# A change to a kernel

A Trainium2 kernel in raw Bass. Each change is traced through the code before it is run; then its result is given, and at the end why.

## The inputs

From the reference program:

~~~python
kernel_name = 'mk_macaron_d1_jaxref_r4_37a46c'
_drawn_inputs = setup_inputs
def setup_inputs(seed: int=0):
    np.random.seed(seed)
    _w = jnp.asarray
    def _L0_attn_setup():
        import jax, jax.numpy as jnp
        import numpy as np
        H = 16
        def _split_heads(t):
            B, N, D = t.shape
            return t.reshape(B, N, H, D // H).transpose(0, 2, 1, 3)
        key = jax.random.key(seed)
        ks = jax.random.split(key, 9)
        B, N, D = (4, 1024, 256)
        mk = lambda k, shape: jax.random.normal(k, shape, dtype=jnp.float32) * 0.02
        return {'x': jax.random.normal(ks[0], (B, N, D), dtype=jnp.float32), 'Wq': mk(ks[1], (D, D)), 'bq': mk(ks[2], (D,)), 'Wk': mk(ks[3], (D, D)), 'bk': mk(ks[4], (D,)), 'Wv': mk(ks[5], (D, D)), 'bv': mk(ks[6], (D,)), 'Wo': mk(ks[7], (D, D)), 'bo': mk(ks[8], (D,))}
    _L0_attn_in = _L0_attn_setup()
    def _L0_ffn_setup():
        import jax, jax.numpy as jnp
        import numpy as np
        E = 8
        K = 2
        CF = 1.25
        key = jax.random.key(seed)
        kx, kr, kg, ku, kd = jax.random.split(key, 5)
        D, F = (256, 1024)
        x = jax.random.normal(kx, (4, 512, D), dtype=jnp.float32)
        router_w = 0.02 * jax.random.normal(kr, (E, D), dtype=jnp.float32)
        wg = jax.random.normal(kg, (E, D, F), dtype=jnp.float32) / np.sqrt(D)
        wu = jax.random.normal(ku, (E, D, F), dtype=jnp.float32) / np.sqrt(D)
        wd = jax.random.normal(kd, (E, F, D), dtype=jnp.float32) / np.sqrt(F)
        return {'x': x, 'router_w': router_w, 'wg': wg, 'wu': wu, 'wd': wd}
    _L0_ffn_in = _L0_ffn_setup()
    _d = {'L0_attn_x': _L0_attn_in['x'], 'L0_attn_Wq': _L0_attn_in['Wq'], 'L0_attn_bq': _L0_attn_in['bq'], 'L0_attn_Wk': _L0_attn_in['Wk'], 'L0_attn_bk': _L0_attn_in['bk'], 'L0_attn_Wv': _L0_attn_in['Wv'], 'L0_attn_bv': _L0_attn_in['bv'], 'L0_attn_Wo': _L0_attn_in['Wo'], 'L0_attn_bo': _L0_attn_in['bo'], 'L0_ffn_router_w': _L0_ffn_in['router_w'], 'L0_ffn_wg': _L0_ffn_in['wg'], 'L0_ffn_wu': _L0_ffn_in['wu'], 'L0_ffn_wd': _L0_ffn_in['wd']}
    _x0 = _d['L0_attn_x']
    _d['L0_attn_x'] = jax.random.normal(jax.random.fold_in(jax.random.key(seed), 1), (4, 2048, 256), dtype=_x0.dtype)
    del _x0
    return _d
def setup_inputs(seed=0):
    import zlib
    import numpy as np
    out = dict(_drawn_inputs(seed))
    spreads = {}
    factors = {'L0_attn_Wq': 26.057,
     'L0_attn_bq': 200.0,
     'L0_attn_Wv': 8.0,
     'L0_attn_bv': 5.917,
     'L0_attn_Wo': 6.276}
    for name, (base, spread) in spreads.items():
        noise = np.random.default_rng([zlib.crc32(name.encode()), seed]).standard_normal(out[name].shape)
        drawn = base * np.exp(spread * noise) if base else spread * noise
        out[name] = jnp.asarray(drawn.astype(out[name].dtype))
    for name, factor in factors.items():
        out[name] = (out[name] * factor).astype(out[name].dtype)
    return out
~~~

## The kernel

This version passes the check below. Parts that the changes do not touch are left out, as marked.

~~~python
import concourse.bass as bass
from concourse import mybir
from contextlib import ExitStack
from collections import namedtuple
def macaron_block(nc, x, wq, bq, wv, bv, wo, bo, router_w, wg, wu, wd, out):
    f32, f16, b16, i32, u32, i16 = (mybir.dt.float32, mybir.dt.float16, mybir.dt.bfloat16,
                               mybir.dt.int32, mybir.dt.uint32, mybir.dt.int16)
    ALU, ACT, AX = mybir.AluOpType, mybir.ActivationFunctionType, mybir.AxisListType
    add, sub, mult = ALU.add, ALU.subtract, ALU.mult
    P = 128
    B, SEQ, D = x.shape
    N = B * SEQ
    E, _, F = wg.shape
    C = int(1.25 * N / E)
    NT = N // P
    KD = D // P
    FT = F // P
    H = 16
    DH = D // H
    HS = float((DH ** 0.5) ** -0.25)
    QTOP = 2.0 ** 14
    BT = SEQ // P
    QUADS = BT // 4
    ST = C // P
    CH = 4
# ... lines 26 to 31 stand in the diff
    TC = NT // G4
    LT = 8
    LP = NT // LT
    EPS = 1e-5
    XSCALE = 2.0 ** 10
    WTOP = 13
    LOOP_STEPS = 56
    HSHIFT = 2.0 ** -39
    ROUNDS = 5
    RADIX = 8
    HALF_BITS = 15
    LOWS = 1 << HALF_BITS
    CUTS = RADIX - 1
    BY_DVE = 5
    NEVER = float(1 << 20)
    ONE = 1 << 23
    ROUND = 1.5 * 2.0 ** 23
    HALF = (P - 1) / 2
    xf = x.rearrange("b n d -> (b n) d")
    of = out.rearrange("b n d -> (b n) d")
    x_v = xf.rearrange("(t p) d -> p t d", p=P)
    o_v = of.rearrange("(t p) d -> p t d", p=P)
    ctx = ExitStack()
    with ctx:
        def sb(name, shape, dt):
            return ctx.enter_context(nc.sbuf_tensor(name, shape, dt))
        def sem(name):
            return ctx.enter_context(nc.semaphore(name))
        bank = [ctx.enter_context(nc.psum_tensor(f"bank{i}", [P, 512], f32)) for i in range(8)]
        RW = D + E
        rows_d = nc.dram_tensor("rows_d", [N, RW], f32, kind="Internal").ap()
        x1_d = nc.dram_tensor("x1_d", [N, D], f32, kind="Internal").ap()
        rows_v = rows_d[:, 0:D].rearrange("(t p) c -> p t c", p=P)
        weights_v = rows_d[:, D:RW].rearrange("(c g p) w -> p g c w", p=P, g=G4)
        x1_v = x1_d.rearrange("(t p) d -> p t d", p=P)
        xs = sb("xs", [P, NT, D], f32)
        flat = xs[:, :, :].rearrange("p t d -> p (t d)")
        hcols = FT * C
        hid = flat[:, 0:hcols].bitcast(f16).rearrange("p (a f c) -> p a f c", a=2, f=FT)
        stage = flat[:, hcols:hcols + ST * D].rearrange("p (s d) -> p s d", s=ST)
# ... lines 72 to 88 left out
        slot_b = sb("slot_b", [P, ST], f32)
# ... lines 90 to 124 left out
        hot_b = sb("hot_b", [P, 2, LT, ST], b16)
        hot_v = sb("hot_v", [P, 2, LT, 2, ST], b16)
        id_next = sb("id_next", [P, ST], u32)
        id_cur = sb("id_cur", [P, ST], u32)
        w_next = sb("w_next", [P, ST], f32)
        w_tmp = sb("w_tmp", [P, ST], f32)
        w_fac = sb("w_fac", [P, ST], f32)
# ... lines 132 to 137 left out
        wdn = sb("w16_d", [P, 2, FT, D], f16)
# ... lines 139 to 142 left out
        gat_w = sb("gat", [P, ST, RW], f32)
        gat = gat_w[:, :, :].rearrange("p s c -> p (s c)").bitcast(f16).rearrange("p (s c) -> p s c", s=ST)
        xT = sb("xT", [P, 2 * KD, C], f16)
# ... lines 146 to 149 left out
        act_s = unit_buf[:, 0:2 * CW].rearrange("p (b c) -> p b c", b=2)
        h32 = unit_buf[:, 2 * CW:(2 + HB) * CW].rearrange("p (b c) -> p b c", b=HB)
# ... lines 152 to 165 left out
        qb = gat[:, :, :].rearrange("p s c -> p (s c)")[:, 0:4 * G4 * D].bitcast(f32).rearrange(
            "p (b t d) -> p b t d", b=2, t=G4)
        ekb = xT[:, :, :].rearrange("p k c -> p (k c)")[:, 0:4 * G4 * D].bitcast(f32).rearrange(
# ... lines 169 to 184 left out
        s_const = sem("constants_ready")
        s_rwld = sem("router_loaded")
        s_boot = sem("boot_steps_dve")
        s_boota = sem("boot_steps_act")
        s_bootpe = sem("boot_steps_pe")
        s_gstep = sem("pool_const_steps")
        s_bootx = sem("boot_scale_steps")
        s_passed = sem("waits_passed")
        s_atw = sem("attention_loaded")
        def ffn_sems(p):
            names = ("loaded kept stat_ready rstd_ready xn_ready hi_ready lo_ready stored0 stored1 turned turned_ok cent_ready "
                     "logit_ready logit_out dstep ex_ready w_ready wt_turned masked signed parts_ready counted cuts_ready ranked "
                     "offset_ready slots_ready back_turned hot_a_ready hot_b_ready hot_v_ready piece_used ids_ready "
                     "raw_g raw_u raw_d amax_ready amax_all scales_ready gu_hi gu_lo d_hi d_lo cur_ready "
                     "g_ready u_ready s_ready h32_ready hhi_ready h_ready d_ready d_out landed added "
                     "wfac_ready").split()
            first = E * "ab".index(p)
            scaled = "ab".index(p)
            only_first = ("loaded", "amax_ready", "amax_all")
            return namedtuple("FfnSems", names + ["first", "scaled"])(
                *(None if scaled and n in only_first else sem(f"{n}_{p}") for n in names), first, scaled)
        class Chain:
            def __init__(self, eng, sm):
                self.eng, self.sm, self.base, self.n = eng, sm, 0, 0
            def mark(self, ins):
                self.n += 1
                return ins.then_inc(self.sm, 1)
            def wait(self):
                self.eng.wait_ge(self.sm, self.base + self.n)
            def step(self, ins):
                self.mark(ins)
                self.wait()
            def enter(self, i, per):
                self.start, self.per = self.base + self.n, per
                self.base, self.n = self.start + i * per, 0
# ... lines 220 to 227 stand in the diff
        at = namedtuple("AttentionSems", at_names)(*(sem(f"at_{n}") for n in at_names))
        x1_first = sem("at_x1_first")
        xt_in = [sem(f"at_rows_turned{r}") for r in range(2)]
        qt_in = [sem(f"at_queries_turned{r}") for r in range(2)]
        block = ctx.enter_context(nc.Block())
        bank16 = [b[:, :].bitcast(f16) for b in bank]
        def settle(eng):
            eng.sem_inc(s_passed, 1)
        def scales(ch, v, a, s, inv):
            ch.step(v.tensor_scalar_max(s, a, 2.0 ** -20))
            ch.step(v.tensor_scalar(s.bitcast(i32), s.bitcast(i32), 0x7F800000, None, ALU.bitwise_and))
            ch.step(v.tensor_scalar(s.bitcast(i32), s.bitcast(i32), -1.0, float((254 + WTOP) * ONE), mult, add))
            ch.step(v.tensor_scalar(inv.bitcast(i32), s.bitcast(i32), -1.0, float(254 * ONE), mult, add))
        def raw_src(n):
            pick = (lambda w: w[n:n + 1, :, :]) if isinstance(n, int) else (lambda w: w[bass.ds(n, 1), :, :])
            return [pick(wg).rearrange("o (k p) f -> p (o k) f", p=P),
                    pick(wu).rearrange("o (k p) f -> p (o k) f", p=P),
                    pick(wd).rearrange("o (j p) d -> p (o j) d", p=P)]
        raw_dst = [raw[0].rearrange("p (k f) -> p k f", k=KD),
                   raw[1].rearrange("p (k f) -> p k f", k=KD),
                   raw[2].rearrange("p (j d) -> p j d", j=FT)]
        def halves(m, h):
            if m < 2:
                r = raw_dst[m][:, :, h * F // 2:(h + 1) * F // 2]
                w = wgu[m][:, :, :, h * F // 2:(h + 1) * F // 2]
            else:
                r = raw_dst[2][:, h * FT // 2:(h + 1) * FT // 2, :]
                w = wdn[:, :, h * FT // 2:(h + 1) * FT // 2, :]
            return r, w[:, 0], w[:, 1]
        def bc(ap, axis, n):
            ap = ap.unsqueeze(axis)
            shape = list(ap.shape)
            shape[axis] = n
            return ap.to_broadcast(shape)
        def col(ap, i, n=1):
            return ap[:, i:i + n] if isinstance(i, int) else ap[:, bass.ds(i, n)]
# ... lines 264 to 266 left out
        def tiles(ap, t, n):
            return ap[:, t:t + n] if isinstance(t, int) else ap[:, bass.ds(t, n)]
# ... lines 269 to 304 left out
        def _(pool):
# ... lines 306 to 308 left out
            for m in (ident, ident16):
                gs.mark(pool.affine_select(out=m[:, :], in_=m[:, :], compare_op=ALU.not_equal, fill=1.0, base=0,
                                           pattern=[[-1, P]], channel_multiplier=1))
            for S in sems:
                for sm, n in ((S.stored0, 16), (S.stored1, 16), (S.turned_ok, 2), (S.lo_ready, 2), (S.logit_out, 1),
                              (S.s_ready, 2), (S.h32_ready, 2), (S.h_ready, HB), (S.d_out, 2), (S.d_ready, 1),
                              (S.piece_used, 2)):
                    pool.sem_inc(sm, n)
            pool.sem_inc(at.x2, 2)
            small = dict(allow_small_or_imprecise_dtypes=True)
            gs.mark(pool.iota(edesc[:, :], [[-1, E]], base=E, channel_multiplier=0, **small))
            gs.step(pool.memset(mhalf[:, :], -0.5))
            gs.mark(pool.iota(slot_a[:, :, :], [[1, P], [0, LT]], base=0, channel_multiplier=0, **small))
            gs.mark(pool.iota(slot_b[:, :], [[P, ST]], base=P, channel_multiplier=0, **small))
            gs.mark(pool.iota(val[:, :, 0], [[1, NT]], base=1, channel_multiplier=0, **small))
            gs.mark(pool.iota(val[:, :, 1], [[0, NT]], base=0, channel_multiplier=1, **small))
            gs.mark(pool.memset(ones_sq[:, :], 1.0))
            for r in range(ROUNDS):
                gs.mark(pool.iota(cuts_at[:, r, 0:CUTS], [[RADIX ** (ROUNDS - 1 - r), CUTS]],
                                  base=RADIX ** (ROUNDS - 1 - r), channel_multiplier=0, **small))
            gs.step(pool.memset(cuts_at[:, :, CUTS:], 0.0))
            gs.mark(pool.tensor_scalar(cuts_at[:, :, BY_DVE:CUTS], cuts_at[:, :, BY_DVE:CUTS], 0.5, None, sub))
            pool.wait_ge(s_boot, 2)
            for k in range(CUTS):
                gs.mark(pool.tensor_scalar(enough[:, k, :], sel8[:, :], float(C) - (0 if k < BY_DVE else N / 2) - NEVER,
                                           NEVER, mult, add))
            for m, weight in enumerate((1.0, -0.5)):
                gs.mark(pool.tensor_scalar(sel16[:, m, :], sel8[:, :], weight, None, mult))
            gs.step(pool.affine_select(out=before_e[:, :], in_=same_e[:, :], compare_op=ALU.is_gt, fill=0.0, base=0,
                                       pattern=[[1, P]], channel_multiplier=-1))
            pool.sem_inc(s_const, 1)
            def list_piece(S, n, i):
                r, at = i % 2, slice(i * LT, (i + 1) * LT)
                pool.wait_ge(S.hot_b_ready, LP * n + i + 1)
                pool.tensor_tensor(hot_v[:, r], bc(hot_b[:, r], 2, 2), bc(val[:, at, :], 3, ST), mult).then_inc(S.hot_v_ready, 1)
# ... lines 344 to 354 stand in the diff
                        list_piece(S, e + 1, i)
                    gather(S, e + 1)
                for s in range(ST):
                    pool.wait_ge(S.d_out, ST * e + s + 1 + 2)
                    settle(pool)
                    pool.indirect_dma_start(
                        out=dst, out_offset=bass.IndirectOffsetOnAxis(ap=id_cur[:, s:s + 1], axis=0),
                        in_=stage[:, s, :], in_offset=None, bounds_check=N - 1, compute_op=add).then_inc(S.added, 16)
                pool.wait_ge(S.added, 16 * ST * e + 16 * ST)
                pool.sem_inc(S.landed, 1)
            def ffn(S, dst, head, beside):
                def power(q, r):
                    pool.wait_ge(S.stat_ready, q + 1)
                    pool.tensor_tensor(rstd[:, r, :], rstd[:, r, :], mhalf[:, :], ALU.pow).then_inc(S.rstd_ready, 1)
                def low(q, r):
                    pool.wait_ge(S.hi_ready, q + 1)
                    pool.tensor_tensor(rows[:, r, :, D:2 * D], xn[:, r, :, :], rows[:, r, :, 0:D],
                                       sub).then_inc(S.lo_ready, 1)
                def step(i, beside):
                    power(2 * i + 1, 1)
                    low(2 * i, 0)
                    beside(2 * i)
                    power(2 * i + 2, 0)
                    low(2 * i + 1, 1)
                    beside(2 * i + 1)
                power(0, 0)
                beside(-1)
                for i in range(head):
                    step(i, beside)
                with pool.Fori(head, STEPS - 1) as i:
                    step(i, nothing)
                power(2 * STEPS - 1, 1)
                low(2 * STEPS - 2, 0)
                low(2 * STEPS - 1, 1)
                for stored in (S.stored0, S.stored1):
                    pool.wait_ge(stored, 16 + 16 * STEPS + (16 * G4 if stored is S.stored0 else 0))
                gather(S, 0)
                pool.wait_ge(S.kept, 16 * (1 if S is sems[0] else B * QUADS))
# ... lines 393 to 422 left out
                        keys_low(*now)
                        queries_low(*now)
            ffn(sems[0], x1_d, 0, nothing)
            batches(pool, body)
            ffn(sems[1], of, 4, nothing)
        @block.sync
        def _(sp):
            sp.dma_start(rw8[:, :], router_w).then_inc(s_rwld, 16)
            sp.dma_start(wq32[:, :, :], wq.rearrange("(k p) d -> p k d", p=P)).then_inc(s_rwld, 16)
            sp.dma_start(bq32[:, :], bq.unsqueeze(0).to_broadcast([2, D])).then_inc(s_rwld, 16)
            def pair(ap, i):
                return col(ap, i * PAIR, PAIR)
            def store_rows(S, i):
                for b in range(2):
                    sp.wait_ge(S.lo_ready, 2 * i + b + 1 + 2)
                    sp.dma_start(col(rows_v, i * PAIR + b * G4, G4), rows32[:, b]).then_inc((S.stored0, S.stored1)[b], 16)
            def load_x(loaded, src_v, i):
                sp.dma_start(pair(xs, i), pair(src_v, i)).then_inc(loaded, 16)
            def load_quad(loaded, src_v, q):
                sp.dma_start(col(xs, q * G4, G4), col(src_v, q * G4, G4)).then_inc(loaded, 16)
            def ffn_in(S, src_v):
                load_quad(S.loaded, src_v, 0)
                sp.wait_ge(S.loaded, 16)
                load_quad(S.loaded, src_v, 1)
                sp.wait_ge(S.loaded, 32)
                load_x(S.loaded, src_v, 1)
                with sp.Fori(0, STEPS - 2) as i:
                    sp.wait_ge(S.loaded, 16 * i + 48)
                    load_x(S.loaded, src_v, i + 2)
                    store_rows(S, i)
                store_rows(S, STEPS - 2)
                store_rows(S, STEPS - 1)
                first_raw(S)
            def first_raw(S):
                for dst, src, loaded in zip(raw_dst, raw_src(0), (S.raw_g, S.raw_u, S.raw_d)):
# ... lines 458 to 481 stand in the diff
                    sp.dma_start(weights_v[:, g], wT[:, g * P:(g + 1) * P].rearrange(
                        "p (c w) -> p c w", w=E)).then_inc(S.stored0, 16)
# ... lines 484 to 490 stand in the diff
            for dst, src in ((wv32[:, :, :], wv.rearrange("(k p) d -> p k d", p=P)),
                             (wo32[:, :, :], wo.rearrange("(k p) d -> p k d", p=P)),
                             (bo_b[:, :], bo.unsqueeze(0).to_broadcast([P, D]))):
                sp.dma_start(dst, src).then_inc(s_atw, 16)
            sp.dma_start(bv_p[:, :], bv.rearrange("(k p) -> p k", p=P), allow_slow_non_contiguous=True).then_inc(s_atw, 16)
            experts(sems[0])
            def load_quads(n, q, quads):
                wait_for(sp, at.x1_in, 16 * n)
                sp.dma_start(xs[:, q * G4:(q + quads) * G4], x1_v[:, q * G4:(q + quads) * G4]).then_inc(at.x1_in, 16)
            def keep(q):
                sp.wait_ge(at.x2, 2 * q + 2 + 2)
                settle(sp)
                sp.dma_start(col(o_v, q * G4, G4), col(xs, q * G4, G4)).then_inc(sems[1].kept, 16)
            def turn_x(b, j):
                q = QUADS * b + j
                sp.wait_ge(at.lo, q + 1)
                settle(sp)
                wait_for(sp, at.q, 2 * (q - 1))
                settle(sp)
                sp.dma_start_transpose(at_xt[j % 2].rearrange("p t c n -> p (t c) n"),
                                       at_rows[j].rearrange("p t c -> p (t c)")).then_inc(xt_in[j % 2], 16)
            def turn_q(b, j):
                q = QUADS * b + j
                sp.wait_ge(at.qlo, q + 1)
                settle(sp)
                wait_for(sp, at.out, 2 * (q + 1 - QUADS))
                settle(sp)
                sp.dma_start_transpose(qT[:, G4 * j:G4 * (j + 1)].rearrange("p t c n -> p (t c) n"),
                                       qrow[:, j % 2].rearrange("p t c -> p (t c)")).then_inc(qt_in[j % 2], 16)
            def body(b, steps):
                for j in steps:
                    _, ahead, _, _, past, done = quads(b, j)
                    late = not (isinstance(b, int) and b == 0) and j < 2
                    if past and not late:
# ... lines 525 to 562 left out
        def _(act):
# ... lines 564 to 566 left out
            def ffn_in(S, head, beside):
# ... lines 568 to 571 left out
                def turned(q):
                    for k in range(2):
                        act.wait_ge(S.turned, 2 * q + k + 1)
# ... lines 575 to 580 left out
                def step(i, beside):
                    high(i, 0)
                    turned(2 * i - 1)
                    logits_out(i - 1)
                    beside(2 * i)
                    high(i, 1)
                    turned(2 * i)
                    beside(2 * i + 1)
                def exponentials(h):
                    act.wait_ge(S.cent_ready, h + 1)
                    act.activation(route_part(t1, h), route_part(lg, h), ACT.Exp).then_inc(S.ex_ready, 1)
                high(0, 0)
                beside(-1)
                high(0, 1)
                beside(0)
                turned(0)
                beside(1)
                for i in range(1, 1 + head):
                    step(i, beside)
                with act.Fori(1 + head, STEPS - 1) as i:
                    step(i, nothing)
                high(STEPS - 1, 0)
                turned(2 * STEPS - 3)
                logits_out(STEPS - 2)
                high(STEPS - 1, 1)
                exponentials(0)
                turned(2 * STEPS - 2)
                turned(2 * STEPS - 1)
                logits_out(STEPS - 1)
                exponentials(1)
                for r in range(2 * ROUNDS):
                    act.wait_ge(S.cuts_ready, r + 1)
                    for k in range(BY_DVE, CUTS):
                        act.activation(masks[:, k, :], key, ACT.Sign, scale=-1.0, bias=cand[:, k:k + 1]).then_inc(S.signed, 1)
                    act.wait_ge(S.counted, 2 * r + 1)
                    act.activation(parts[:, :], bank[4][:, 0:CUTS * E], ACT.Copy).then_inc(S.parts_ready, 1)
            def unit_silu(S, e, u):
                act.wait_ge(S.g_ready, UNITS * e + u + 1)
                act.wait_ge(S.h32_ready, UNITS * e + u + 1)
# ... lines 620 to 626 stand in the diff
                act.wait_ge(S.cur_ready, e + 1)
                for u in range(UNITS):
                    unit_silu(S, e, u)
                    if u:
                        unit_hi(S, e, u - 1)
                    if u in (1, 3):
                        if u == 1:
                            act.wait_ge(S.raw_d, 16 * e + 16)
                            act.wait_ge(S.d_ready, ST * e + 1)
                        split_hi(2, u // 2, S.d_hi)
                unit_hi(S, e, UNITS - 1)
                for s in range(ST):
                    act.wait_ge(S.d_ready, ST * e + s + 1 + 1)
                    if s == 0:
                        act.wait_ge(S.landed, e + 1)
                        act.wait_ge(S.wfac_ready, e + 1)
                    act.activation(stage[:, s, :], bank[4 + s % 2][:, 0:D], ACT.Copy,
                                   scale=w_fac[:, s:s + 1]).then_inc(S.d_out, 1)
                    k = s - SPLIT_FROM
                    if not last and 0 <= k < 4:
                        if k == 0:
                            act.wait_ge(S.scales_ready, e + 2)
                        if k < 2:
                            act.wait_ge((S.raw_g, S.raw_u)[k], 16 * e + 32)
                        split_hi(k % 2, k // 2, S.gu_hi)
            def ffn(S, head, beside):
                if S is sems[0]:
                    act.wait_ge(s_boot, 6)
                    act.activation(rwh[:, 0, :], rw8[:, :], ACT.Copy, scale=rws[0:E, 0:1]).then_inc(s_boota, 1)
                else:
                    act.wait_ge(at.gt, B * QUADS - 2)
                    act.wait_ge(at.q, 2 * B * QUADS)
                ffn_in(S, head, beside)
                act.wait_ge(S.scales_ready, 1)
                for loaded in (S.raw_g, S.raw_u):
# ... lines 662 to 664 left out
                act.wait_ge(S.kept, 16 * (1 if S is sems[0] else B * QUADS))
# ... lines 666 to 731 left out
        def _(dve):
# ... lines 733 to 790 left out
            def ffn_in(S, ch, wait_x, head, beside):
# ... lines 792 to 796 left out
                def moments(r):
                    ch.wait()
                    settle(dve)
# ... lines 800 to 951 left out
                dve.tensor_tensor_scan(wS[:, :], kT[:, :], kT[:, :], 0.0, add, ALU.max).then_inc(S.ranked, 1)
                dve.wait_ge(S.offset_ready, 2)
                ch.step(dve.tensor_scalar(tot[:, 2:3], bank[4][:, 2:3], HALF, None, add))
                dve.scalar_tensor_tensor(rT[:, :], wS[:, :], tot[:, 2:3], kT[:, :], add, mult).then_inc(S.slots_ready, 1)
                weight_scales(S, ch, 0)
                dve.wait_ge(S.back_turned, 1)
                positions(ch, 0, 1)
            def positions(ch, e, n):
                t, p = pos_i[:, :].unsqueeze(2) if n == 1 else t2[:, :, 0:n], pos_b[:, e:e + n, :].rearrange("p e t -> p t e")
                back = bank[5][:, :].rearrange("p (t e) -> p t e", e=E)[:, :, e:e + n]
                ch.step(dve.tensor_scalar(t, back, 1.0 / P, ROUND, mult, add))
                ch.step(dve.tensor_scalar(p, t, ROUND, float(P), sub, mult))
                ch.step(dve.scalar_tensor_tensor(pos_a[:, e:e + n, :].rearrange("p e t -> p t e"), back, HALF, p, add, sub))
            def list_piece(S, n, i):
                r, at = i % 2, slice(i * LT, (i + 1) * LT)
                pa, pb = (col(a[:, :, at], n)[:, 0] for a in (pos_a, pos_b))
                dve.wait_ge(S.piece_used, LP * n + i + 1)
                dve.tensor_tensor(hot_b[:, r], bc(slot_b[:, :], 1, LT), bc(pb, 2, ST),
                                  ALU.is_equal).then_inc(S.hot_b_ready, 1)
                dve.tensor_tensor(hot_a[:, r], bc(pa, 1, P), slot_a[:, :, :], ALU.is_equal).then_inc(S.hot_a_ready, 1)
                if isinstance(n, int) and n == 0:
                    dve.wait_ge(S.hot_b_ready, i + 1)
                    dve.tensor_tensor(hot_v[:, r], bc(hot_b[:, r], 2, 2), bc(val[:, at, :], 3, ST),
                                      mult).then_inc(S.hot_v_ready, 1)
            def list_read(S, ch, n):
                dve.wait_ge(S.piece_used, LP * n + LP + 2)
                ch.step(dve.tensor_scalar(w_tmp[:, :], bank[6][:, 0:ST], 1.0, float(P), ALU.max, mult))
                dve.scalar_tensor_tensor(id_next[:, :], bank[6][:, ST:2 * ST], -float(P), w_tmp[:, :], add,
                                         add).then_inc(S.ids_ready, 1)
                ch.mark(dve.tensor_scalar(w_next[:, :], bank[6][:, 0:ST], 1.0, 0.5 / (HSHIFT * XSCALE), ALU.min, mult))
            def unit(S, e, u):
                dve.wait_ge(S.u_ready, UNITS * e + u + 1)
                dve.wait_ge(S.s_ready, UNITS * e + u + 1 + 2)
                dve.wait_ge(S.h_ready, UNITS * e + u + 1)
# ... lines 986 to 992 stand in the diff
            def expert(S, ch, e, last):
                n = e + 1
                dve.wait_ge(S.scales_ready, e + 1)
                ch.mark(dve.tensor_copy(sc_cur[:, 2:3], sc_next[:, 2:3]))
                ch.mark(dve.tensor_scalar(sc_cur[:, 4:5], sc_next[:, 0:1], HSHIFT, None, mult))
                ch.mark(dve.tensor_scalar(sc_cur[:, 5:6], sc_next[:, 3:4], sc_next[:, 4:5], sc_next[:, 5:6], mult, mult))
                ch.wait()
                dve.tensor_scalar(sc_cur[:, 3:4], sc_next[:, 3:4], 1.0 / XSCALE, None, mult).then_inc(S.cur_ready, 1)
                for u in range(UNITS):
                    unit(S, e, u)
                    if u:
                        unit_lo(S, e, u - 1)
# ... lines 1005 to 1011 stand in the diff
                        dve.scalar_tensor_tensor(w_fac[:, :], kept, sc_cur[:, 5:6], w_next[:, :], mult,
                                                 mult).then_inc(S.wfac_ready, 1)
                    if last:
                        continue
                    if u in AMAX_AT and not S.scaled:
                        m, i = AMAX_AT[u]
                        ch.mark(weight_amax(S, m, n, i))
                    if u in PIECE_AT:
                        list_piece(S, n, PIECE_AT[u])
                    if u == 26:
                        list_read(S, ch, n)
                unit_lo(S, e, UNITS - 1)
                if not last:
                    if not S.scaled:
                        ch.wait()
                        dve.tensor_reduce(am[:, :], am4[:, :, :], AX.X, ALU.max).then_inc(S.amax_ready, 1)
                        weight_top(S, n)
                    weight_scales(S, ch, n)
                    for k in range(4):
                        dve.wait_ge(S.gu_hi, 4 * n + k + 1)
                        split_lo(k % 2, k // 2, S.gu_lo)
            def ffn(S, wait_x, head, beside):
                ch = Chain(dve, S.dstep)
                ffn_in(S, ch, wait_x, head, beside)
                route(S, ch)
                for i in range(LP):
                    list_piece(S, 0, i)
                list_read(S, ch, 0)
                positions(ch, 1, E - 1)
                for k in range(4):
                    dve.wait_ge(S.gu_hi, k + 1)
                    split_lo(k % 2, k // 2, S.gu_lo)
                with dve.Fori(0, E - 1) as e:
                    ch.enter(e, 3 + 1 + 2 + (0 if S.scaled else 12 + 4))
# ... lines 1046 to 1057 left out
            def stats(b, j):
# ... lines 1059 to 1069 left out
                settle(dve)
# ... lines 1071 to 1075 left out
            def finish(b, j):
                q = QUADS * b + j
                for k in range(2):
                    dve.wait_ge(at.out, 2 * q + k + 1)
                    settle(dve)
# ... lines 1081 to 1130 left out
            def body(b, steps):
                for j in steps:
# ... lines 1133 to 1136 left out
                    if m is not None and j == 0:
# ... lines 1138 to 1142 left out
                    if m is not None and j == 0:
# ... lines 1144 to 1148 left out
                    if m is not None and j == 0:
# ... lines 1150 to 1152 left out
                    if m is not None and j == 0:
# ... lines 1154 to 1172 left out
            def x_loaded(i, r):
                first = isinstance(i, int) and i == 0
                dve.wait_ge(sems[0].loaded, 16 * (r + 1 if first else i + 2))
# ... lines 1176 to 1181 left out
        def _(pe):
# ... lines 1183 to 1196 left out
            def ffn_in(S, head, beside):
                def turn(q, r):
                    pe.wait_ge(S.lo_ready, q + 1 + 2)
                    for k in range(2):
# ... lines 1201 to 1206 left out
                        i.then_inc(S.turned, 1)
                def logits(q, r):
                    for k in range(2):
                        pe.wait_ge(S.turned_ok, 2 * q + k + 1 + 2)
                        for t in range(2):
                            o = (r * G4 + 2 * k + t) * E
                            for j, (a, w) in enumerate(HALVES):
# ... lines 1214 to 1252 left out
                    else:
                        pe.wait_ge(S.signed, (CUTS - BY_DVE) * r + k - BY_DVE + 1)
                    for g in range(4):
                        mm = pe.matmul(bank[4][:, k * E:(k + 1) * E], masks[:, k, g * P:(g + 1) * P],
                                       sel16[:, k // BY_DVE, :], start=(g == 0), stop=(g == 3))
                    if last:
                        mm.then_inc(S.counted, 1)
                for r in range(2 * ROUNDS):
                    order = (0, 1, 2, BY_DVE, 3, 4, BY_DVE + 1)
                    for k in order:
                        tally(r, k, k == order[-1])
                    pe.wait_ge(S.parts_ready, r + 1)
                    pe.matmul(bank[2][:, 0:CUTS * E], ones_sq[:, :], parts[:, :], start=True, stop=True).then_inc(S.counted, 1)
                if not S.scaled:
                    weight_turn(S, 0)
                pe.wait_ge(S.ranked, 1)
                pe.matmul(bank[4][:, 0:1], same_e[:, :], cnt[:, 0:1], start=True, stop=True)
                pe.matmul(bank[4][:, 1:2], before_e[:, :], cnt[:, 1:2], start=True, stop=True).then_inc(S.offset_ready, 1)
                if not S.scaled:
                    weight_spread(S, 0)
                pe.wait_ge(S.ranked, 2)
                pe.matmul(bank[4][:, 2:3], before_e[:, :], wS[:, 4 * P - 1:4 * P], start=True,
                          stop=True).then_inc(S.offset_ready, 1)
                pe.wait_ge(S.slots_ready, 1)
                for g in range(G4):
                    last = pe.transpose(back[:, g], rT[:, g * P:(g + 1) * P], ident[:, :])
                last.then_inc(S.back_turned, 1)
            def list_piece(S, n, i):
                pe.wait_ge(S.hot_a_ready, LP * n + i + 1)
                pe.wait_ge(S.hot_v_ready, LP * n + i + 1)
                for t in range(LT):
                    last = pe.matmul(bank[6][:, 0:2 * ST], hot_a[:, i % 2, :, t],
                                     hot_v[:, i % 2, t].rearrange("p v s -> p (v s)"),
                                     start=(i == 0 and t == 0), stop=(i == LP - 1 and t == LT - 1))
                last.then_inc(S.piece_used, 1)
# ... lines 1288 to 1298 stand in the diff
                        for j, (a, w) in enumerate(HALVES):
                            for k in range(KD):
                                mm = pe.matmul(bank[2 * m + u % 2][:, 0:CW], wgu[m][:, w, k, f * P:(f + 1) * P],
                                               xT[:, a * KD + k, c * CW:(c + 1) * CW],
                                               start=(j == 0 and k == 0), stop=(j == 2 and k == KD - 1))
                        mm.then_inc(done, 1)
                    if not last and u in PE_PIECE_AT:
# ... lines 1306 to 1313 stand in the diff
                            mm = pe.matmul(bank[4 + s % 2][:, 0:D], hid[:, a, f, s * P:(s + 1) * P], wdn[:, w, f, :],
                                           start=(f == 0 and j == 0), stop=(f == FT - 1 and j == 2))
                    mm.then_inc(S.d_ready, 1)
                    if not last and not S.scaled and s == AMAX_TURN:
                        weight_turn(S, n)
                    if not last and not S.scaled and s == AMAX_SPREAD:
                        weight_spread(S, n)
            def ffn(S, head, beside):
                ffn_in(S, head, beside)
                route(S)
                for i in range(LP):
                    list_piece(S, 0, i)
                with pe.Fori(0, E - 1) as e:
                    expert(S, e, False)
                expert(S, E - 1, True)
            def attention_start():
                for k in range(KD):
                    if k == 0:
                        pe.wait_ge(at.dstep, KD)
                    i = pe.matmul(bank[7][:, k * D:(k + 1) * D], mbv[:, k, :], wo32[:, k, :], start=True, stop=True)
                i.then_inc(at.a, 1)
            def queries(b, j, k):
                q = QUADS * b + j
                wait_for(pe, at.cent, q)
                if k == 0:
                    pe.wait_ge(xt_in[j % 2], turned_by((b, j)))
                for t in range(2):
                    for n, (a, w) in enumerate(HALVES):
                        for d in range(KD):
                            i = pe.matmul(bank[2 + k][:, t * D:(t + 1) * D], at_xt[j % 2][:, 2 * k + t, a * KD + d, :],
                                          wq16[:, w, d, :], start=(n == 0 and d == 0), stop=False)
                    i = pe.matmul(bank[2 + k][:, t * D:(t + 1) * D], bq_one[:, :], bq16[:, :], start=False, stop=True)
                i.then_inc(at.q, 1)
            def keys(b, j):
                pe.wait_ge(at.eklo, QUADS * b + j + 1)
                for t in range(G4):
                    for m in range(KD):
                        for n, (a, w) in enumerate(HALVES):
# ... lines 1352 to 1359 left out
            def finish(b, j):
# ... lines 1361 to 1364 left out
                for k in range(2):
                    if j:
                        pe.wait_ge(at.x2, 2 * q + k - 1 + 2)
                    for t in range(2):
                        for n, (a, w) in enumerate(HALVES):
# ... lines 1370 to 1394 left out
            def body(b, steps):
                for j in steps:
                    _, _, turned, _, past, done = quads(b, j)
# ... lines 1398 to 1401 left out
                    if turned:
                        queries(*turned, 0)
                    if j == 0 and in_batches(b - 1):
                        m2_turn(b - 1)
                    if turned:
                        queries(*turned, 1)
# ... lines 1408 to 1453 left out
~~~

## The check

Each version is built for the chip and then run in the instruction-level simulator with its race detector on. The run must end, and the outputs must be finite and agree with the reference within bounds. A version can fail by a data race, a semaphore race, a deadlock, NaN or inf, wrong values, a read of memory that it has not written, or a refusal by the build. The simulator fills memory that was never written with NaN and refuses most reads of bytes that still belong to an earlier tile. The race detector takes semaphore waits and drains, with what follows from them, as order. Queue order serves between TensorE's matmuls and transposes, except in the row-tile case below; on another engine it does not order a compute instruction's write after an earlier compute instruction's read, whatever the distance. It also counts as data races, when nothing orders them, two engines on one PSUM bank and 32-partition quadrant, reads included; two matmuls from different row tiles of one tiling mode into one bank and quadrant; and two Pool instructions in which different Q7 cores both read or both write the same 16 partitions, the cores being counted from each operand's start partition. A wait on an engine's compute instruction covers its earlier compute instructions. Most reads of SBUF or PSUM bytes last written under another tensor's name are refused, padding included.

## Change 1, to the kernel above

~~~diff
--- before.py
+++ after.py
@@ -26,6 +26,9 @@
     CW = C // CH
     HB = 4
     UNITS = FT * CH
+    PARTS = ((0,), (1, 2), (3, 4), (5, 6, 7), (8, 9))
+    NEEDED_BY = [s * P // CW for s in range(ST)]
+    READ_TILL = [((s + 1) * P - 1) // CW for s in range(ST)]
     G4 = 4
     PAIR = 2 * G4
     STEPS = NT // PAIR
@@ -220,8 +223,8 @@
             def leave(self, trips):
                 assert self.n == self.per, (self.n, self.per)
                 self.base, self.n = self.start + trips * self.per, 0
-        gathered = [sem(f"gathered{j}") for j in range(ST // 2)]
-        turned = [sem(f"rows_turned{j}") for j in range(ST // 2)]
+        gathered = [sem(f"gathered{j}") for j in range(len(PARTS))]
+        turned = [sem(f"rows_turned{c}") for c in range(CH)]
         sems = [ffn_sems("a"), ffn_sems("b")]
         at_names = ("x1_in stat rstd xn hi lo q cent ex qs qhi qlo ekhi eklo gt gt_out "
                     "out x2 ctx ctm a m_amax m_max m_scale m_hi m_lo dstep").split()
@@ -344,11 +347,12 @@
             def gather(S, n):
                 pool.wait_ge(S.ids_ready, n + 1)
                 settle(pool)
-                for s in range(ST):
-                    pool.indirect_dma_start(
-                        out=gat_w[:, s, :], out_offset=None, in_=rows_d,
-                        in_offset=bass.IndirectOffsetOnAxis(ap=id_next[:, s:s + 1], axis=0),
-                        bounds_check=N - 1).then_inc(gathered[s // 2], 16)
+                for j, blocks in enumerate(PARTS):
+                    for s in blocks:
+                        pool.indirect_dma_start(
+                            out=gat_w[:, s, :], out_offset=None, in_=rows_d,
+                            in_offset=bass.IndirectOffsetOnAxis(ap=id_next[:, s:s + 1], axis=0),
+                            bounds_check=N - 1).then_inc(gathered[j], 16)
             def expert(S, e, dst, last):
                 if not last:
                     for i in range(LP):
@@ -458,24 +462,24 @@
                     sp.dma_start(dst, src).then_inc(loaded, 16)
             def load_raw(S, n):
                 src = raw_src(n)
-                sp.wait_ge(gathered[ST // 2 - 1], 32 * (n + S.first))
+                sp.wait_ge(gathered[-1], 16 * len(PARTS[-1]) * (n + S.first))
                 settle(sp)
                 for m, (loaded, split) in enumerate(((S.raw_g, S.gu_lo), (S.raw_u, S.gu_lo), (S.raw_d, S.d_lo))):
                     sp.wait_ge(split, n * (4 if m < 2 else 2))
                     sp.dma_start(raw_dst[m], src[m]).then_inc(loaded, 16)
             def turn_rows(S, n, units=None):
-                for s in range(ST):
-                    if units is not None and s % 2 == 0:
-                        chunk = ((s + 2) * P - 1) // CW
-                        sp.wait_ge(S.u_ready, units - CH + chunk + 1)
-                        settle(sp)
-                    if s % 2 == 0:
-                        sp.wait_ge(gathered[s // 2], 32 * (n + S.first) + 32)
-                        settle(sp)
-                    if units is not None and s and s % 2 == 0:
-                        sp.wait_ge(turned[s // 2 - 1], 32 * (n + S.first) + 32)
-                        settle(sp)
-                    sp.dma_start_transpose(xT[:, :, s * P:(s + 1) * P], gat[:, s, 0:2 * D]).then_inc(turned[s // 2], 16)
+                for j, blocks in enumerate(PARTS):
+                    sp.wait_ge(gathered[j], 16 * len(blocks) * (n + S.first + 1))
+                    settle(sp)
+                    for s in blocks:
+                        c = NEEDED_BY[s]
+                        if units is not None and (s == 0 or READ_TILL[s] > READ_TILL[s - 1]):
+                            sp.wait_ge(S.u_ready, units + FT * (READ_TILL[s] + 1))
+                            settle(sp)
+                        if units is not None and s and NEEDED_BY[s - 1] < c:
+                            sp.wait_ge(turned[c - 1], 16 * NEEDED_BY.count(c - 1) * (n + S.first + 1))
+                            settle(sp)
+                        sp.dma_start_transpose(xT[:, :, s * P:(s + 1) * P], gat[:, s, 0:2 * D]).then_inc(turned[c], 16)
             def experts(S):
                 sp.wait_ge(S.w_ready, 2)
                 for g in range(G4):
@@ -484,7 +488,7 @@
                 turn_rows(S, 0)
                 with sp.Fori(0, E - 1) as e:
                     load_raw(S, e + 1)
-                    turn_rows(S, e + 1, UNITS * e + UNITS)
+                    turn_rows(S, e + 1, UNITS * e)
                 sp.wait_ge(S.landed, E + 1)
             ffn_in(sems[0], x_v)
             sp.dma_start(x1_v, xs[:, :, :]).then_inc(sems[0].kept, 16)
@@ -620,7 +624,7 @@
                 act.activation(act_s[:, u % 2, :], bank[u % 2][:, 0:CW], ACT.Silu,
                                scale=sc_cur[:, 3:4]).then_inc(S.s_ready, 1)
             def unit_hi(S, e, u):
-                f, c = divmod(u, CH)
+                c, f = divmod(u, FT)
                 act.wait_ge(S.h32_ready, UNITS * e + u + 1 + 2)
                 act.activation(hid[:, 0, f, c * CW:(c + 1) * CW], h32[:, u % HB, :], ACT.Copy).then_inc(S.hhi_ready, 1)
             def expert(S, e, last):
@@ -986,7 +990,7 @@
                 dve.scalar_tensor_tensor(h32[:, u % HB, :], bank[2 + u % 2][:, 0:CW], sc_cur[:, 4:5], act_s[:, u % 2, :],
                                          mult, mult).then_inc(S.h32_ready, 1)
             def unit_lo(S, e, u):
-                f, c = divmod(u, CH)
+                c, f = divmod(u, FT)
                 dve.wait_ge(S.hhi_ready, UNITS * e + u + 1)
                 dve.tensor_tensor(hid[:, 1, f, c * CW:(c + 1) * CW], h32[:, u % HB, :],
                                   hid[:, 0, f, c * CW:(c + 1) * CW], sub).then_inc(S.h_ready, 1)
@@ -1005,7 +1009,7 @@
                     if u in (2, 4):
                         dve.wait_ge(S.d_hi, 2 * e + u // 2)
                         split_lo(2, u // 2 - 1, S.d_lo)
-                    if u == 5:
+                    if u == UNITS - FT + 1:
                         dve.wait_ge(S.landed, e + 1)
                         ch.mark(dve.tensor_copy(id_cur[:, :], id_next[:, :]))
                         kept = gat_w[:, :, D + e] if isinstance(e, int) else gat_w[:, :, bass.ds(e + D, 1)][:, :, 0]
@@ -1288,11 +1292,10 @@
             def expert(S, e, last):
                 n = e + 1
                 for u in range(UNITS):
-                    f, c = divmod(u, CH)
-                    if u < CH:
-                        for j in range(-(-u * CW // (2 * P)), -(-(u + 1) * CW // (2 * P))):
-                            pe.wait_ge(turned[j], 32 * (e + S.first) + 32)
-                    if u in (0, UNITS // 2):
+                    c, f = divmod(u, FT)
+                    if f == 0:
+                        pe.wait_ge(turned[c], 16 * NEEDED_BY.count(c) * (e + S.first + 1))
+                    if u in (0, FT // 2):
                         pe.wait_ge(S.gu_lo, 4 * e + (2 if u == 0 else 4))
                     for m, (free, done) in enumerate(((S.s_ready, S.g_ready), (S.h32_ready, S.u_ready))):
                         pe.wait_ge(free, UNITS * e + u + 1)
@@ -1306,8 +1309,7 @@
                         list_piece(S, n, PE_PIECE_AT[u])
                 pe.wait_ge(S.d_lo, 2 * e + 2)
                 for s in range(ST):
-                    chunk = ((s + 1) * P - 1) // CW
-                    pe.wait_ge(S.h_ready, UNITS * e + UNITS - CH + chunk + 1 + HB)
+                    pe.wait_ge(S.h_ready, UNITS * e + FT * (READ_TILL[s] + 1) + HB)
                     pe.wait_ge(S.d_out, ST * e + s + 1)
                     for f in range(FT):
                         for j, (a, w) in enumerate(HALVES):
~~~

### Trace

1. The diff hunk by hunk.
- Constants: `PARTS`, `NEEDED_BY` and `READ_TILL` are added.
- Semaphores: `gathered` stays at five; `turned` goes from five (per pair) to four (per column chunk).
- Pool `gather`: the same ten gathers into `gat_w`, counted per part.
- SP `load_raw` and `turn_rows`: new wait values and a new grouping of the transposes into `xT`; the caller passes `UNITS * e`.
- ACT `unit_hi`, DVE `unit_lo` and PE `expert`: units run chunk-major, touching `hid`.
- DVE: the `id_cur`/`w_fac` step moves from u = 5 to u = `UNITS - FT + 1`.
- PE: the `turned`, `gu_lo` and `h_ready` waits change.

2. Constants by hand. N = 8192, C = 1280, ST = 10, CW = 320, FT = 8, UNITS = 32. `NEEDED_BY` for s = 0..9 is 0,0,0,1,1,2,2,2,3,3, with counts 3,2,3,2. `READ_TILL` is 0,0,1,1,1,2,2,3,3,3. `PARTS` names each of 0..9 once. All names are defined after `CW`, `ST` and `P`. The inner `turned` names in ACT `ffn_in` and PE `body` are local to other functions, so the list is not shadowed in `expert`.

3. Does PE read `xT` before it is written? Chunk 0 is columns 0..319: blocks 0, 1, 2, all on `turned[0]`, and PE waits for 48*(e+first+1). Chunk 1 is 320..639: block 2 is already covered, 3 and 4 are on `turned[1]` (32 per expert). Chunk 2 is 640..959: blocks 5, 6, 7 on `turned[2]`. Chunk 3 is 960..1279: block 7 is covered, 8 and 9 are on `turned[3]`. Each value is the full sum for all experts so far, so no partial 16 can meet it unless a later expert's increment arrives early; step 4 looks at that.

4. Can a transpose for expert e+1 overwrite columns that PE still reads, or raise `turned` early? SP waits `u_ready` at s = 0 for 32e+8, s = 2 for 32e+16, s = 5 for 32e+24, s = 7 for 32e+32. Block 2 has its last reader in chunk 1, units 8..15, covered by 32e+16. Blocks 3 and 4 inherit that wait. Block 7 is read until chunk 3 and gets 32e+32; 8 and 9 follow. `u_ready` is on the second matmul group of the unit, and matmuls complete in program order, so the G group is covered as well. As for the counts, the first increment of `turned[0]` for e+1 follows unit 7, of `turned[1]` unit 15, of `turned[2]` unit 23, of `turned[3]` unit 31. PE passed the matching wait at units 0, 8, 16, 24. No early increment can occur.

5. SP's own waits on `turned[c-1]`: at s = 3, 5 and 8 it waits for 48, 32 and 48 times (n+first+1). All DMAs feeding those sums (0-2, 3-4, 5-7) are issued before the wait. With n = e+1 and first = 8 in the second FFN, the first FFN has contributed eight rounds. The sums agree and nothing circular appears.

6. Gather counts: `gathered[0]` gets 16 per expert, `[1]`, `[2]` and `[4]` get 32, `[3]` gets 48. `turn_rows` waits `16 * len(blocks) * (n + S.first + 1)` ahead of the part's first block. `load_raw` waits 32*(n+first) on `gathered[-1]`, for the previous expert, already reached. The DMA ordering rule of the Trainium skill's DMA page (only the full increment means landed) is respected.

7. PE now reaches its last `turned` wait only at unit 24, where it used to be by unit 3. Can Pool gather e+1 into `gat_w` while expert e's transposes still read it, or bump `gathered` before SP's wait? Pool waits `ids_ready`, incremented in `list_read` at DVE u == 26. DVE `unit(26)` has waited `u_ready` 32e+27, hence PE passed unit 24 and all four `turned` waits. The last transposes were issued after every SP wait on `gathered`. The order holds, with two units to spare. The same chain covers the offsets: `id_next` is rewritten only after gather e is complete.

8. The moved DVE step, u = 25. It reads `gat_w[:, :, D + e]`: `unit(25)` waited for 32e+26, past `turned[3]`, so all ten gathers have landed. At the old u = 5 only chunk 0 would be certain. It must also run before `id_next` and `w_next` are replaced at u = 26. DVE queue order alone does not order a write after a read, so the question is which wait stands between. `list_read` opens with `ch.step(...)` on `w_tmp`, which waits for a later DVE instruction and thus covers the `id_cur` copy and the `w_fac` read. Both writes come after it. The next gather also comes after `ids_ready`, so its writes to `gat_w` follow the read.

9. The `ch` count: one `mark` moved within the trip, and `enter`'s `per` is a sum, so it stays equal. The step sits above `if last: continue`, so the last expert has it too. Its operand `sc_cur[:, 5:6]` was waited on at the expert's start by `ch.wait()`.

10. Did anything between u = 5 and 25 depend on the `landed` wait? `id_cur` and `w_fac` are written only in the moved step. `hid` low halves follow `hhi_ready`, and ACT waited `kept` itself; units 1..4 of the old order already ran without `landed`. ACT's `stage` writes have their own `landed` wait. Pool's next `landed` increment needs `d_out`, which needs `wfac_ready`, so the DVE wait is passed first. The lines that place `AMAX_AT` and the pieces are left out, but they touch other printed buffers.

11. Weight halves: `halves` splits f at 4. Chunk-major order meets f = 4 at u = 4, and the wait `u in (0, FT // 2)` asks for 4e+4 there. DVE makes all four low splits before starting the expert's units, so this wait is reachable.

12. `hid` indices: ACT, DVE and PE all use `c, f = divmod(u, FT)`; 32 units cover every (f, c). Down block s waits h_ready for 32e + 8*(READ_TILL+1) + 4: s = 0 needs 8 units, s = 2 needs 16, s = 7 needs 32. These are exactly the chunks up to the last one whose columns the block reads. Overwriting by e+1 follows `h32_ready`, itself after `u_ready` of e+1, behind all down matmuls of e.

13. Deadlock: PE's units of e need only transposes of e; SP issues `load_raw(e+1)` before waiting on gather e+1; Pool's gather e+1 needs DVE u = 26; DVE u = 25 needs scatter e-1, which Pool does before expert e. ACT needs `wfac_ready` only after its units, and PE's units do not depend on it. No cycle closes. PSUM banks still go by `u % 2`, so no bank pairing changes.

14. Weighing. No fault is found. The riskiest access is the late `gat_w` and `id_next` read at u = 25, one unit before `list_read`; it is closed by `unit(25)`'s `u_ready` wait on one side and the `ch.step` in `list_read` on the other. The forecast is that the version passes, with some doubt left for unprinted lines.

Verdict before the run: it passes the check (chance of passing: 88 in 100).

### Result

The version passed the check. It also gave the right result on a Trainium2 chip.

## Why change 1 passed

A near version failed with a data race:

~~~text
RaceCondition: Single-core race (core 0)
READ(gat) without proper synchronization with prior op WRITE(gat) that updates gathered2 to 16, but this READ only waited on gathered2 >= 0. The prior op is SDMA packets on SWDGE queue 0 (qPoolDynamic) engines 0,1,2,3,4,5,6,7,8,9,10,11,12,13,14,15 (#3 on engine 0).
Prior Instruction I-159 :  PL DMACopy out=[dt.float32@gat_set+792:[[2640, 128], [1, 264]]] in=[dt.float32@rows_d_set:[[264, 8192], [1, 264]], dt.uint32@id_next_set+3:[[10, 128], [1, 1]], R[Pool_val_8191_157]] queue=qPoolDynamic mode=Copy oob_is_err=True cce_op=AluOpType.bypass single_packet=False ant_dge_precooked=False  update:S[gathered2]+=16
[cut]
~~~

From that version to this one:

~~~diff
--- before.py
+++ after.py
@@ -1010,5 +1010,5 @@
                         dve.wait_ge(S.d_hi, 2 * e + u // 2)
                         split_lo(2, u // 2 - 1, S.d_lo)
-                    if u == 5:
+                    if u == UNITS - FT + 1:
                         dve.wait_ge(S.landed, e + 1)
                         ch.mark(dve.tensor_copy(id_cur[:, :], id_next[:, :]))
~~~

At risk is the DVE read `kept = gat_w[:, :, D + e]`, which touches all ten gathered blocks. In the printed lines, its order after the gathers runs through PE: gathers, then SP's `gathered[j]` waits, transposes, PE's `turned[c]` wait, and `u_ready`. PE now takes `turned[c]` only at `f == 0`, at units 0, 8, 16 and 24. At `u == UNITS - FT + 1`, which is 25, `unit(25)` has waited for `u_ready` 32e+26. PE has therefore passed `turned[3]`, and every part has landed.

The near version kept `u == 5`. There `u_ready` 32e+6 covers only `turned[0]`, that is blocks 0, 1 and 2, fed by `gathered[0]` and `gathered[1]`. The message names the first uncovered one: a write at `gat_set+792`, and 792 / 264 = 3, so block 3, on `gathered2`, which the read had waited on only at `>= 0`. The printed part of the message does not show the reader, but the one line that differs moves a single read of `gat`, the `w_fac` read, and the move ends the fault. Before the change, PE took every `turned` wait by unit 3, which protected the same line at u = 5.

The deciding rule comes from the DMA skill page: only the full completion increment shows that data has landed. On the other side, `ch.step` in `list_read` at u = 26 orders the reads of `id_next` and `w_next` before their rewrites.

The trace in hindsight. The forecast was right. Step 8 decided it: it found that "At the old u = 5 only chunk 0 would be certain" and that u = 25 lies behind `turned[3]`, which is what the near version's race on `gathered2` bears out. The recounts hold: `turned` totals per expert 48, 32, 48, 32; `u_ready` waits 32e+8, 32e+16, 32e+24 and 32e+32; `h_ready` needs of 8, 16 and 32 units. Step 10 rests on left-out lines for `AMAX_AT` and the placement of the pieces; the pass settles that doubt for the simulator, and the correct chip result shows no harm in that run.

To carry over. When a change delays an engine's waits on per-chunk semaphores, list every other engine that relied on those waits at second hand, and check that a read spanning all chunks, such as the one of `gat_w`, comes after the last of them.
